# A change to a kernel

A Trainium2 kernel in raw Bass. Each change is traced through the code before it is run; then its result is given, and at the end why.

## The inputs

From the reference program:

~~~python
kernel_name = 'mk_gnn_resnorm_d1_gnn_r8_120e50'
_drawn_inputs = setup_inputs
def setup_inputs(seed: int=0):
    np.random.seed(seed)
    _w = jnp.asarray
    def _rec_inputs():
        import jax
        import jax.numpy as jnp
        _gk = jax.random.key(seed)
        x = -0.000202 + 1 * jax.random.normal(jax.random.fold_in(_gk, 1), (6250, 128), jnp.float32)
        src = jax.random.randint(jax.random.fold_in(_gk, 2), (100000,), 0, 6250, jnp.int32)
        dst = jnp.minimum((6250 * jax.random.uniform(jax.random.fold_in(_gk, 3), (100000,)) ** 2.0).astype(jnp.int32), 49999)
        _o = jnp.argsort(dst, stable=True)
        src = src[_o]
        dst = dst[_o]
        edge_attr_128 = -8.16379e-05 + 0.999858 * jax.random.normal(jax.random.fold_in(_gk, 12), (100000, 128), jnp.float32)
        return (x, src, dst, edge_attr_128)
    x, src, dst, edge_attr_128 = _rec_inputs()
    def _L0_gnn_setup():
        import jax, jax.numpy as jnp
        import numpy as np
        N, E, D = (6250, 100000, 128)
        SLOPE = 0.2
        key = jax.random.key(seed)
        ks = jax.random.split(key, 8)
        x = jax.random.normal(ks[0], (N, D), dtype=jnp.float32)
        alpha = jax.random.normal(ks[1], (E, D), dtype=jnp.float32)
        Wl = jax.random.normal(ks[2], (D, D), dtype=jnp.float32) / np.sqrt(D).astype(np.float32)
        bl = jax.random.normal(ks[3], (D,), dtype=jnp.float32) * 0.01
        Wr = jax.random.normal(ks[4], (D, D), dtype=jnp.float32) / np.sqrt(D).astype(np.float32)
        br = jax.random.normal(ks[5], (D,), dtype=jnp.float32) * 0.01
        src = jax.random.randint(ks[6], (E,), 0, N, dtype=jnp.int64)
        dst = jax.random.randint(ks[7], (E,), 0, N, dtype=jnp.int64)
        return {'x': x, 'alpha': alpha, 'Wl': Wl, 'bl': bl, 'Wr': Wr, 'br': br, 'src': src, 'dst': dst}
    _L0_gnn_all = _L0_gnn_setup()
    _L0_gnn_in = {k: v for k, v in _L0_gnn_all.items() if k in ('Wl', 'bl', 'Wr', 'br')}
    del _L0_gnn_all
    return {'x': x, 'src': src, 'dst': dst, 'edge_attr_128': edge_attr_128, 'L0_gnn_Wl': _L0_gnn_in['Wl'], 'L0_gnn_bl': _L0_gnn_in['bl'], 'L0_gnn_Wr': _L0_gnn_in['Wr'], 'L0_gnn_br': _L0_gnn_in['br']}
def setup_inputs(seed=0):
    import zlib
    import numpy as np
    out = dict(_drawn_inputs(seed))
    spreads = {}
    factors = {'L0_gnn_bl': 8.0, 'L0_gnn_br': 8.0}
    for name, (base, spread) in spreads.items():
        noise = np.random.default_rng([zlib.crc32(name.encode()), seed]).standard_normal(out[name].shape)
        drawn = base * np.exp(spread * noise) if base else spread * noise
        out[name] = jnp.asarray(drawn.astype(out[name].dtype))
    for name, factor in factors.items():
        out[name] = (out[name] * factor).astype(out[name].dtype)
    return out
~~~

## The kernel

This version passes the check below. Parts that the changes do not touch are left out, as marked.

~~~python
def build_gnn_layer(nc, x, src, dst, edge_attr, w_left, b_left, w_right, b_right, out):
    from contextlib import ExitStack
    import concourse.bass as bass
    from concourse import mybir
    f32, i32, bf16 = mybir.dt.float32, mybir.dt.int32, mybir.dt.bfloat16
    ALU = mybir.AluOpType
    ACT = mybir.ActivationFunctionType
    EngineType = mybir.EngineType
    P = 128
    N, D = x.shape
    E = src.shape[0]
    BLOCKS = -(-N // P)
    ROWS_LAST = N - (BLOCKS - 1) * P
    WIDE = 4
    CHUNKS = -(-E // (8 * P)) * 8
    SHORT = CHUNKS * P - E
    CR, SR = CHUNKS // 8, SHORT // 8
    SPLIT = SHORT * (P - 1)
    PAIRS = CHUNKS + BLOCKS - 1
    STEPS = PAIRS // WIDE
    PR = PAIRS // 8
    GE = WIDE * P
    SLOTS = 8
    ATTRS = 5
    LINES = 7
# ... lines 26 to 28 left out
    TINY = 1.0e-15
    FAR = 16384.0
# ... lines 31 to 39 stand in the diff
    chunk_dram = nc.dram_tensor("chunk_rows", [CHUNKS, CW], i32, kind="Internal").ap()
    line_dram = nc.dram_tensor("step_lines", [STEPS, 2 * GE], bf16, kind="Internal").ap()
    ctx = ExitStack()
    with ctx:
        def sb(name, shape, dt=f32):
            return ctx.enter_context(nc.sbuf_tensor(name, shape, dt))
        def pb(name, shape=(P, 512), dt=f32):
            return ctx.enter_context(nc.psum_tensor(name, list(shape), dt))
        def sem(name):
            return ctx.enter_context(nc.semaphore(name))
        right3 = sb("right3", [P, BLOCKS * 3 * D], bf16)
        right_v = right3[:, :].rearrange("p (b j d) -> p j b d", b=BLOCKS, j=3)
        right_f = right3[:, :].bitcast(f32)
        recip = right_f[:, 0:BLOCKS * P]
        xT_all = right_f[:, BLOCKS * D // 2:].rearrange("p (b n) -> p b n", b=BLOCKS)
        acc = sb("acc", [P, 2, ACC + 4])
        x_all, hl_all = (acc[:, :, :].rearrange("p c n -> p (c n)")[:, i * BLOCKS * D:(i + 1) * BLOCKS * D]
                         .rearrange("p (b c) -> p b c", b=BLOCKS) for i in range(2))
        attr = sb("attr", [P, ATTRS, WIDE, D])
        line = sb("line", [P, LINES, 2 * GE], bf16)
# ... lines 60 to 63 left out
        away = sb("away", [P, WIDE, P])
# ... lines 65 to 67 left out
        B = sb("B", [P, 2, GE])
# ... lines 69 to 73 left out
        step_t = sb("step_t", [P, STEPS * 4], i32)
        ident = sb("ident", [P, P])
# ... lines 76 to 80 left out
        node_i = sb("node_i", [P, 1], i32)
        eight_i = sb("eight_i", [P, 8], i32)
# ... lines 83 to 89 stand in the diff
        small = sb("small", [PR, 16, 8])
        small_i = sb("small_i", [PR, 4, 8], i32)
        step_f = sb("step_f", [PR, 4, 2, 4])
# ... lines 93 to 102 stand in the diff
        attr_f, xg_f = flat(attr[:, :, :, :]), flat(xg[:, :, :, :])
        iota_i = xg_f[:, 0:PAIRS].bitcast(i32)
        iota_f = xg_f[:, 1024:1024 + PAIRS]
# ... lines 106 to 111 stand in the diff
        rel2 = B[0:PR, :, :].rearrange("p a e -> p (a e)").rearrange("p (t e) -> p t e", t=8)
        lines = s[0:PR, :, :, :].rearrange("p a i d -> p (a i d)").bitcast(bf16)\
            .rearrange("p (s h j e) -> p s h j e", s=2, h=2, j=4)
        y = attr_f[:, 0:2 * CH * D].rearrange("p (c b d) -> p c b d", c=2, b=CH)
        ps_u = [pb("ps_u0"), pb("ps_u1")]
        ps_sT = [pb("ps_sT0"), pb("ps_sT1")]
        ps_z = pb("ps_z")
        ps_w = pb("ps_w", (P, 2, 512))
# ... lines 120 to 141 stand in the diff
        rows_in = [sem(f"rows_in{i}") for i in range(SLOTS)]
        away_ok = sem("away_ok"); oh_ok = sem("oh_ok"); ohT_ok = sem("ohT_ok")
        u_ps = sem("u_ps"); v_ok = sem("v_ok"); s_ok = sem("s_ok"); sT_ps = sem("sT_ps")
        F_ok = sem("F_ok"); B_ok = sem("B_ok"); z_ok = sem("z_ok"); gap_ok = sem("gap_ok"); carried_ok = sem("carried_ok")
# ... lines 146 to 153 stand in the diff
        SURE = "the tables are counted on the chip from dst, whose values are nodes"
        def regs(engine, part, k, top):
            at = step_t[32 * part:32 * part + 1, 4 * k:4 * k + 4]
            tops = top if isinstance(top, tuple) else (top,) * 4
            loaded = nc.values_load_multi_w_load_instructions(
                at, engines=[engine], min_val=0, max_val=max(tops), skip_runtime_bounds_check_because=SURE)[1]
            return [nc.s_assert_within(a, min_val=0, max_val=b, skip_runtime_bounds_check_because=SURE)
                    for a, b in zip(loaded, tops)]
        LAST = (SPARE, BLOCKS * P, P, BLOCKS * P)
# ... lines 163 to 166 left out
        def _(sp):
            sp.dma_start(w_in[:, 0, :], w_left).then_inc(w_in_s, 16)
            sp.dma_start(w_in[:, 1, :], w_right).then_inc(w_in_s, 16)
            for c in range(CH):
                b0, b1 = c * CH, min((c + 1) * CH, BLOCKS - 1)
                if c == CH - 1:
                    sp.wait_ge(c_set, 1)
                    sp.dma_start(x_all[0:ROWS_LAST, BLOCKS - 1, :], x[(BLOCKS - 1) * P:N, :])\
                        .then_inc(x_in[c], 16)
# ... lines 176 to 187 stand in the diff
                if c == CH - 1:
                    sp.dma_start(rows_dram[last128:N, D:2 * D], hl_all[0:ROWS_LAST, BLOCKS - 1, :]).then_inc(rows_out[c], 16)
# ... lines 190 to 212 left out
            for c in range(CH):
                b0, b1 = c * CH, min((c + 1) * CH, BLOCKS - 1)
                sp.wait_ge(msg_ok, STEPS - SLOTS + 1 + c)
                if c == CH - 1:
                    sp.dma_start(xf[c][0:ROWS_LAST, CH - 1, :], x[(BLOCKS - 1) * P:N, :]).then_inc(xf_in[c], 16)
                sp.dma_start(xf[c][:, 0:b1 - b0, :],
                             x[b0 * P:b1 * P, :].rearrange("(b p) d -> p b d", p=P)).then_inc(xf_in[c], 16)
# ... lines 220 to 226 stand in the diff
                sp.dma_start(out[b0 * P:b1 * P, :].rearrange("(b p) d -> p b d", p=P),
                             y[:, c % 2, 0:b1 - b0, :]).then_inc(out_s[c % 2], 16)
            sp.wait_ge(out_s[0], 16 * 5)
            sp.wait_ge(out_s[1], 16 * 3)
        @block.gpsimd
        def _(pool):
# ... lines 233 to 236 left out
            pool.wait_ge(c_id, 1)
            nc.gpsimd.affine_select(out=ident[:, :], in_=ident[:, :], compare_op=ALU.not_equal, fill=1.0,
                                    base=0, pattern=[[-1, P]], channel_multiplier=1).then_inc(c_id, 1)
# ... lines 240 to 246 stand in the diff
                    out=pair_i[:, t, :], out_offset=None, in_=chunk_dram,
                    in_offset=bass.IndirectOffsetOnAxis(ap=chunk_at[:, t:t + 1], axis=0),
# ... lines 249 to 253 left out
            for k in range(STEPS):
                if k >= SLOTS:
                    pool.wait_ge(msg_ok, k - SLOTS + 1)
                for i in range(WIDE):
                    pool.indirect_dma_start(
# ... lines 259 to 265 stand in the diff
                nc.gpsimd.tensor_tensor(acc[:, 0, cols], acc[:, 0, cols], recip[:, cols], ALU.mult)\
                    .then_inc(near_ok, 1)
        @block.tensor
        def _(pe):
            pe.wait_ge(c_id, 2)
            pe.wait_ge(c_set, 2)
            pe.wait_ge(w_in_s, 32)
            for h in range(2):
                nc.tensor.transpose(ps_wT[:, h * D:(h + 1) * D], w_in[:, h, :], ident[:, :]).then_inc(wT_ps, 1)
            def flip(q):
                blocks = range(q * QUAD, min((q + 1) * QUAD, BLOCKS))
# ... lines 277 to 284 left out
            def left(q):
                pe.wait_ge(xT_sb, q + 1)
                if q >= 2:
                    pe.wait_ge(h_sb, q - 1)
                for i in range(min(QUAD, BLOCKS - q * QUAD)):
# ... lines 290 to 302 stand in the diff
                        for h, (k0, k1) in enumerate(((0, 512), (512, PAIRS))):
# ... lines 304 to 335 stand in the diff
            pe.wait_ge(spare_ok, 2)
            pe.wait_ge(step_in, 64)
            def opening(c):
                pe.wait_ge(xf_in[c], 16 + 16 * (c == CH - 1))
                if c == 0:
                    pe.wait_ge(v_ok, STEPS)
                if c == 1:
                    pe.wait_ge(z_ok, STEPS)
                if c == 2:
                    pe.wait_ge(e_ok, STEPS)
                if c == 3:
# ... lines 347 to 353 stand in the diff
                if has(k + 1):
                    pe.wait_ge(s_ok, k + 2)
                    if k >= 1:
                        pe.wait_ge(z_ok, k)
                    for i in range(WIDE):
                        last = nc.tensor.transpose(ps_sT[(k + 1) % 2][:, i * P:(i + 1) * P], s[:, (k + 1) % 2, i, :],
# ... lines 360 to 375 left out
                if has(k):
# ... lines 377 to 379 left out
                    for i in range(WIDE):
                        last = nc.tensor.transpose(ps_z[:, i * D:(i + 1) * D], z[:, i * P:(i + 1) * P], ident[:, :])
                    last.then_inc(z_ps, 1)
                if has(k - 1):
# ... lines 384 to 390 stand in the diff
                        pe.wait_ge(kept, k - 1)
                    for c in range(2):
                        for i in range(WIDE):
                            place = ps_w[:, c, 0:P] if i == 0 else ps_w[:, c, bass.ds(at[i], P)]
                            last = nc.tensor.matmul(place, ex[:, (k - 1) % 2, c, i, :], onehot[:, (k - 1) % 3, i, :],
                                                    start=(i == 0), stop=False, skip_group_check=True)
                    pe.wait_ge(carried_ok, k)
                    for c in range(2):
                        last = nc.tensor.matmul(ps_w[:, c, bass.ds(at[0], 1)], ident[:, :], carried[:, (k - 1) % 2, c:c + 1],
                                                start=False, stop=True, skip_group_check=True)
                    last.then_inc(sums_ps, 1)
# ... lines 402 to 408 stand in the diff
                    for i in range(n):
                        at = (c * CH + b0 + i) * P
                        last = nc.tensor.matmul(bank[:, i * D:(i + 1) * D], acc[:, 1, at:at + P],
                                                minus[:, :], start=False, stop=(i == n - 1))
# ... lines 413 to 439 stand in the diff
            def turned(q):
                n = min(QUAD, BLOCKS - q * QUAD)
                act.wait_ge(xT_ps, q + 1)
# ... lines 443 to 465 stand in the diff
            for h in range(2):
# ... lines 467 to 484 stand in the diff
                    nc.scalar.activation(gap[:, k % 2:k % 2 + 1], B[:, (k - 1) % 2, GE - 1:GE], ACT.Relu,
                                         bias=B[:, k % 2, 0:1], scale=-1.0).then_inc(gap_ok, 1)
                if has(k - 1):
                    col, new, at, rest = regs(EngineType.Activation, 3, k - 1, LAST)
# ... lines 489 to 528 left out
            def recips(c):
                cols = slice(c * CH * P, (c + 1) * CH * P)
                nc.scalar.activation(recip[:, cols], acc[:, 0, cols], ACT.Ln, bias=tiny[:, 0:1]).then_inc(log_ok, 1)
                act.wait_ge(log_ok, c + 1)
                nc.scalar.activation(recip[:, cols], recip[:, cols], ACT.Exp, scale=-1.0).then_inc(recip_ok, 1)
            act.wait_ge(rel_sb, 2)
            act.wait_ge(r3_ok, QUADS)
            act.wait_ge(step_in, 64)
# ... lines 537 to 560 stand in the diff
        def _(dve):
            n_dv = [0]
            def chained(ins):
                n_dv[0] += 1
# ... lines 565 to 571 stand in the diff
            V.memset(ones_b[:, :], 1.0)
            dve.wait_ge(c_iota, 3)
# ... lines 574 to 576 left out
            V.tensor_copy(iota_n[:, :], iota_f[:, 0:P]).then_inc(const_ok, 1)
            def block_of(dest, i_tile, source, parts):
                chained(V.tensor_scalar(i_tile[0:parts, 0, :], source, 0, None, ALU.max))
# ... lines 580 to 593 stand in the diff
            V.tensor_copy(chunk_at[:, :], chunk).then_inc(at_ok, 1)
            V.tensor_tensor(row(5), eight_f[0:PR, :], chunk, ALU.subtract)
# ... lines 596 to 599 left out
            V.scalar_tensor_tensor(out=step_f[:, 0, :, :], in0=two(chunk), scalar=float(P), in1=two(row(6)),
                                   op0=ALU.mult, op1=ALU.subtract)
            V.tensor_copy(step_f[:, 1, :, :], two(row(5)))
# ... lines 603 to 613 stand in the diff
            V.tensor_tensor(row(11), row(8), row(10), ALU.add)
# ... lines 615 to 624 left out
            V.tensor_copy(step_i[:, :, :, :], step_f[:, :, :, :]).then_inc(step_ok, 1)
            for h in range(2):
# ... lines 627 to 635 stand in the diff
                V.tensor_copy(lines[:, st, 1, :, :], rel2[:, 4 * st:4 * st + 4, :]).then_inc(lines_ok, 1)
# ... lines 637 to 664 stand in the diff
            dve.wait_ge(step_in, 64)
            for c in range(CH):
                dve.wait_ge(rows_out[c], 16 + 16 * (c == CH - 1))
# ... lines 668 to 671 left out
            def body(k):
                if has(k + 1):
                    j = (k + 1) % ATTRS
                    if k >= 0:
                        dve.wait_ge(s_ok, k + 1)
                    dve.wait_ge(attr_in[j], 64 * ((k + 1) // ATTRS + 1))
                    dve.wait_ge(u_ps, k + 2)
                    V.tensor_tensor(v[:, :], ps_u[(k + 1) % 2][:, :], attr[:, j, :, :].rearrange("p i d -> p (i d)"),
                                    ALU.mult).then_inc(v_ok, 1)
                if has(k):
                    dve.wait_ge(line_in[k % LINES], 16 * (k // LINES + 1))
                    dve.wait_ge(sT_ps, k + 1)
                    V.tensor_tensor_scan(ps_F[:, :], line[:, k % LINES, 0:GE], ps_sT[k % 2][:, :],
                                         B[:, (k - 1) % 2, GE - 1:GE], ALU.add, ALU.max).then_inc(F_ok, 1)
                if has(k + 1):
                    dve.wait_ge(v_ok, k + 2)
                    if k >= 1:
                        dve.wait_ge(sT_ps, k)
                    V.scalar_tensor_tensor(out=s[:, (k + 1) % 2, :, :].rearrange("p i d -> p (i d)"), in0=v[:, :],
                                           scalar=SLOPE, in1=v[:, :], op0=ALU.mult, op1=ALU.max).then_inc(s_ok, 1)
                if has(k):
                    dve.wait_ge(F_ok, k + 1)
                    if k >= 1:
                        dve.wait_ge(gap_ok, k)
                    V.tensor_tensor_scan(B[:, k % 2, ::-1], line[:, k % LINES, GE:0:-1], ps_F[:, ::-1], -BIG,
                                         ALU.add, ALU.max).then_inc(B_ok, 1)
                if has(k - 1):
                    dve.wait_ge(e_ok, k)
                    V.tensor_tensor(ex[:, (k - 1) % 2, 1, :, :], ex[:, (k - 1) % 2, 0, :, :],
                                    xg[:, (k - 1) % SLOTS, :, 0:D], ALU.mult).then_inc(msg_ok, 1)
                if has(k):
                    dve.wait_ge(B_ok, k + 1)
                    if k >= 1:
                        dve.wait_ge(z_ps, k)
                    V.tensor_tensor(z[:, :], ps_sT[k % 2][:, :], B[:, k % 2, :], ALU.subtract).then_inc(z_ok, 1)
                if has(k + 3):
                    dve.wait_ge(line_in[(k + 3) % LINES], 16 * ((k + 3) // LINES + 1))
                    if k >= -1:
                        dve.wait_ge(u_ps, k + 2)
                    V.tensor_scalar(onehotT[:, (k + 3) % 2, :], line[:, (k + 3) % LINES, GE:2 * GE], node_f[:, 0:1], None,
                                    ALU.is_equal).then_inc(ohT_ok, 1)
# ... lines 713 to 757 stand in the diff
    import concourse.bacc as bacc
# ... lines 759 to 770 left out
~~~

## The check

Each version is built for the chip and then run in the instruction-level simulator with its race detector on. The run must end, and the outputs must be finite and agree with the reference within bounds. A version can fail by a data race, a semaphore race, a deadlock, NaN or inf, wrong values, a read of memory that it has not written, or a refusal by the build. The simulator fills memory that was never written with NaN and refuses most reads of bytes that still belong to an earlier tile.

## Change 1, to the kernel above

~~~diff
--- before.py
+++ after.py
@@ -31,9 +31,11 @@
     CW = 2 * P + 1
     CH = 7
     QUAD = 4
+    EARLY = 5
     QUADS = -(-BLOCKS // QUAD)
     ACC = (BLOCKS + WIDE - 1) * P
     SPARE = ACC
+    READY = [min(STEPS - 1, (CH * (c + 1) + CHUNKS - 2) // WIDE + 1 - 1) for c in range(CH)]
     assert D == P and SHORT % 8 == 0 and PAIRS % 8 == 0 and BLOCKS % CH == 0
     assert CR <= P and PR <= P and ROWS_LAST < P and SPLIT + (CHUNKS - SHORT) * P == E
     rows_dram = nc.dram_tensor("gather_rows", [N, 2 * D], f32, kind="Internal").ap()
@@ -83,7 +85,8 @@
         eight_f = sb("eight_f", [P, 8])
         bias = sb("bias", [P, 2, D])
         both = sb("both", [P, D])
-        prev_dst = sb("prev_dst", [CR, 8], i32)
+        none = sb("none", [1, 1], i32)
+        minus_b = sb("minus_b", [P, P], bf16)
         eps = sb("eps", [P, 1])
         tiny = sb("tiny", [P, 1])
         chunk_at = sb("chunk_at", [PR, 8], i32)
@@ -93,10 +96,9 @@
         step_i = sb("step_i", [PR, 4, 2, 4], i32)
         stats = sb("stats", [P, CH, 6])
         mv = sb("mv", [P, 2, CH, 2])
-        std = sb("std", [P, 2, CH])
+        logs = sb("logs", [P, 2, CH])
         rstd = sb("rstd", [P, 2, CH])
         shift = sb("shift", [P, 2, CH])
-        whole = [z, v, away[:, :, :].rearrange("p i n -> p (i n)")]
         flat = lambda a: a.rearrange("p s i d -> p (s i d)")
         w_in = flat(ex[:, 0, :, :, :])[:, 0:2 * D].rearrange("p (h d) -> p h d", h=2)
         wT = flat(ex[:, 1, :, :, :])[:, 0:2 * D]
@@ -106,6 +108,8 @@
         count = xg_f[0:1, 2048:2048 + PAIRS]
         hits = xg_f[0:CR, 3072:3072 + 4 * PAIRS].bitcast(bf16).rearrange("p (j k) -> p j k", j=8)
         pair_i = attr_f[0:PR, 0:8 * CW].bitcast(i32).rearrange("p (t c) -> p t c", t=8)
+        dst_rows = line[0:CR, 2:4, :].rearrange("p s e -> p (s e)").bitcast(i32).rearrange("p (j e) -> p j e", j=8)
+        prev_dst = dst_rows[:, :, 0]
         src_f = xg_f[0:PR, 6656:7680].rearrange("p (t e) -> p t e", t=8)
         dst_f = line[0:PR, 0:2, :].rearrange("p s e -> p (s e)").bitcast(f32).rearrange("p (t e) -> p t e", t=8)
         diff = onehot[0:PR, 0:2, :, :].rearrange("p a i n -> p (a i) n")
@@ -120,22 +124,22 @@
         ps_F = pb("ps_F")
         ps_x = [ps_z, ps_F]
         ps_left = [ps_sT[0], ps_u[0]]
-        ps_right = [ps_u[1], ps_sT[1]]
+        ps_right = [ps_u[1], ps_sT[1], ps_sT[0], ps_u[0]]
         ps_wT = ps_sT[1]
         ps_count = ps_w
         ps_col = ps_u[1]
         ps_t = [ps_z, ps_F]
         ps_y = [(ps_u[0][:, :], ps_u[1][:, :]), (ps_sT[0][:, :], ps_sT[1][:, :]),
                 (ps_z[:, :], ps_F[:, :]), (ps_w[:, 0, :], ps_w[:, 1, :])]
-        c_set = sem("c_set"); c_id = sem("c_id"); c_iota = sem("c_iota"); p_set = sem("p_set"); p_in = sem("p_in"); x_out = sem("x_out"); p_ok = sem("p_ok")
+        c_set = sem("c_set"); c_id = sem("c_id"); c_iota = sem("c_iota"); p_in = sem("p_in"); x_out = sem("x_out"); none_ok = sem("none_ok")
         w_in_s = sem("w_in_s"); b_in_s = sem("b_in_s"); x_in = [sem(f"x_in{i}") for i in range(CH)]
         chunks_out = sem("chunks_out"); hits_ok = sem("hits_ok"); count_ps = sem("count_ps"); count_ok = sem("count_ok")
         col_ps = sem("col_ps"); at_ok = sem("at_ok"); pair_in = sem("pair_in"); srcf_ok = sem("srcf_ok")
         rel_ok = sem("rel_ok"); t_ps = sem("t_ps"); src_sb = sem("src_sb"); rel_sb = sem("rel_sb"); lines_ok = sem("lines_ok")
         lines_out = sem("lines_out"); step_ok = sem("step_ok"); step_in = sem("step_in")
         right_ps = sem("right_ps"); wT_ps = sem("wT_ps"); wT_sb = sem("wT_sb")
-        xT_ps = sem("xT_ps"); xT_sb = sem("xT_sb"); h_ps = sem("h_ps"); h_sb = sem("h_sb"); hr_ok = sem("hr_ok"); rem_ok = sem("rem_ok"); r1_ok = sem("r1_ok"); r2_ok = sem("r2_ok"); r3_ok = sem("r3_ok")
-        rows_out = [sem(f"rows_out{i}") for i in range(CH)]; both_ok = sem("both_ok"); dv = sem("dv"); const_ok = sem("const_ok")
+        xT_ps = sem("xT_ps"); xT_sb = sem("xT_sb"); h_ps = sem("h_ps"); h_sb = sem("h_sb"); left1_ps = sem("left1_ps"); left2_ps = sem("left2_ps"); r1_ok = sem("r1_ok"); r2_ok = sem("r2_ok"); r3_ok = sem("r3_ok")
+        rows_out = [sem(f"rows_out{i}") for i in range(CH)]; dv = sem("dv"); const_ok = sem("const_ok")
         spare_ok = sem("spare_ok")
         attr_in = [sem(f"attr_in{i}") for i in range(ATTRS)]
         line_in = [sem(f"line_in{i}") for i in range(LINES)]
@@ -146,8 +150,8 @@
         z_ps = sem("z_ps"); e_ok = sem("e_ok"); factor_ok = sem("factor_ok"); msg_ok = sem("msg_ok")
         sums_ps = sem("sums_ps"); kept = sem("kept"); rest_ok = sem("rest_ok")
         xf_in = [sem(f"xf_in{i}") for i in range(CH)]
-        ratio_ok = sem("ratio_ok"); recip_ok = sem("recip_ok"); near_ok = sem("near_ok"); log_ok = sem("log_ok"); y2_ok = sem("y2_ok"); o_ps = sem("o_ps"); shift_ok = sem("shift_ok")
-        stats_ok = sem("stats_ok"); rstd_ok = sem("rstd_ok"); y_ok = sem("y_ok"); var_ok = sem("var_ok"); std_ok = sem("std_ok")
+        ratio_ok = sem("ratio_ok"); recip_ok = sem("recip_ok"); near_ok = sem("near_ok"); log_ok = sem("log_ok"); half_ok = sem("half_ok"); num_ok = sem("num_ok"); o_ps = sem("o_ps"); shift_ok = sem("shift_ok")
+        stats_ok = sem("stats_ok"); rstd_ok = sem("rstd_ok"); y_ok = sem("y_ok"); var_ok = sem("var_ok"); logs_ok = sem("logs_ok")
         out_s = [sem("out_s0"), sem("out_s1")]
         xf = [xg[:, c, :, :].rearrange("p i d -> p (i d)")[:, 0:CH * D]
               .rearrange("p (b d) -> p b d", b=CH) for c in range(CH)]
@@ -176,12 +180,17 @@
                 sp.dma_start(x_all[:, b0:b1, :],
                              x[b0 * P:b1 * P, :].rearrange("(b p) d -> p b d", p=P)).then_inc(x_in[c], 16)
             last128 = (BLOCKS - 1) * P
+            sp.dma_start(chunk_dram[0:SHORT, 0:P], bass.AP(src.tensor, 0, [[P - 1, SHORT], [1, P]])).then_inc(chunks_out, 16)
+            sp.dma_start(chunk_dram[SHORT:CHUNKS, 0:P], src[SPLIT:E].rearrange("(c e) -> c e", e=P)).then_inc(chunks_out, 16)
+            sp.dma_start(chunk_dram[1:SHORT, P:CW], bass.AP(dst.tensor, P - 2, [[P - 1, SHORT - 1], [1, P + 1]]))\
+                .then_inc(chunks_out, 16)
+            sp.dma_start(chunk_dram[SHORT:CHUNKS, P:CW], bass.AP(dst.tensor, SPLIT - 1, [[P, CHUNKS - SHORT], [1, P + 1]]))\
+                .then_inc(chunks_out, 16)
+            sp.dma_start(chunk_dram[0:1, P + 1:CW], dst[0:P].rearrange("(a e) -> a e", a=1)).then_inc(chunks_out, 16)
+            sp.wait_ge(none_ok, 1)
+            sp.dma_start(chunk_dram[0:1, P:P + 1], none[:, :]).then_inc(chunks_out, 16)
             sp.dma_start(rows_dram[0:last128, 0:D], x[0:last128, :]).then_inc(x_out, 16)
             sp.dma_start(rows_dram[last128:N, 0:D], x[last128:N, :]).then_inc(x_out, 16)
-            sp.wait_ge(p_ok, 1)
-            sp.dma_start(chunk_dram[:, 2 * P:2 * P + 1].rearrange("(p j) a -> p j a", j=8),
-                         prev_dst[:, :].rearrange("p (j a) -> p j a", a=1),
-                         allow_slow_non_contiguous=True).then_inc(chunks_out, 16)
             for c in range(CH):
                 sp.wait_ge(h_sb, -(-CH * (c + 1) // QUAD))
                 b0, b1 = c * CH, min((c + 1) * CH, BLOCKS - 1)
@@ -220,7 +229,6 @@
             for c in range(CH):
                 b0, b1 = c * CH, min((c + 1) * CH, BLOCKS - 1)
                 sp.wait_ge(y_ok, c + 1)
-                sp.wait_ge(y2_ok, c + 1)
                 if c == CH - 1:
                     sp.dma_start(out[(BLOCKS - 1) * P:N, :], y[0:ROWS_LAST, c % 2, CH - 1, :])\
                         .then_inc(out_s[c % 2], 16)
@@ -240,7 +248,8 @@
             nc.gpsimd.memset(x_all[:, BLOCKS - 1, :], 0.0).then_inc(c_set, 1)
             pool.wait_ge(c_id, 2)
             nc.gpsimd.tensor_scalar(minus[:, :], ident[:, :], -1.0, None, ALU.mult).then_inc(c_set, 1)
-            pool.wait_ge(chunks_out, 80)
+            nc.gpsimd.tensor_scalar(minus_b[:, :], ident[:, :], -1.0, None, ALU.mult).then_inc(c_set, 1)
+            pool.wait_ge(chunks_out, 96)
             pool.wait_ge(at_ok, 1)
             for t in range(8):
                 pool.indirect_dma_start(
@@ -259,7 +268,7 @@
                         out=xg[:, k % SLOTS, i, :], out_offset=None, in_=rows_dram,
                         in_offset=bass.IndirectOffsetOnAxis(ap=srcT[:, k * WIDE + i:k * WIDE + i + 1], axis=0),
                     ).then_inc(rows_in[k % SLOTS], 16)
-            for c in range(CH):
+            for c in range(EARLY):
                 cols = slice(c * CH * P, (c + 1) * CH * P)
                 pool.wait_ge(recip_ok, c + 1)
                 nc.gpsimd.tensor_tensor(acc[:, 1, cols], acc[:, 1, cols], recip[:, cols], ALU.mult)
@@ -290,13 +299,32 @@
                     last = nc.tensor.matmul(ps_left[q % 2][:, i * D:(i + 1) * D], xT_all[:, q * QUAD + i, :],
                                             wT[:, 0:D], start=True, stop=True)
                 last.then_inc(h_ps, 1)
+            def right(q):
+                if q == 0:
+                    pe.wait_ge(at_ok, 1)
+                if q == 2:
+                    pe.wait_ge(h_sb, QUADS)
+                if q >= 4:
+                    pe.wait_ge(r3_ok, q - 3)
+                for i in range(min(QUAD, BLOCKS - q * QUAD)):
+                    last = nc.tensor.matmul(ps_right[q % 4][:, i * D:(i + 1) * D], xT_all[:, q * QUAD + i, :],
+                                            wT[:, D:2 * D], start=True, stop=True, skip_group_check=True)
+                last.then_inc(right_ps, 1)
+            def less(q, j, done):
+                n = min(QUAD, BLOCKS - q * QUAD)
+                nc.tensor.matmul(ps_right[q % 4][:, 0:n * D], minus_b[:, :], right_v[:, j, q * QUAD:q * QUAD + n, :],
+                                 start=False, stop=True, skip_group_check=True).then_inc(done, 1)
+            def across(tile, t0, bank):
+                for t in range(4):
+                    last = nc.tensor.transpose(bank[:, t * PR:(t + 1) * PR], tile[:, t0 + t, :], ident[0:PR, 0:PR])
+                last.then_inc(t_ps, 1)
             flip(0)
             pe.wait_ge(wT_sb, 1)
             for q in range(QUADS):
                 if q + 1 < QUADS:
                     flip(q + 1)
                 left(q)
-                if q == 1:
+                if q == 2:
                     pe.wait_ge(const_ok, 1)
                     for j in range(8):
                         pe.wait_ge(hits_ok, j + 1)
@@ -304,32 +332,33 @@
                             last = nc.tensor.matmul(ps_count[0:1, h, 0:k1 - k0], ones_b[0:CR, :], hits[:, j, k0:k1],
                                                     start=(j == 0), stop=(j == 7))
                     last.then_inc(count_ps, 1)
-                if q == 2:
+                if q == 3:
                     pe.wait_ge(count_ok, 2)
                     for t in range(8):
                         last = nc.tensor.matmul(ps_col[0:PR, t:t + 1], count.rearrange("a (p t) -> a p t", t=8)[:, :, t],
                                                 ones[0:1, :], start=True, stop=True)
                     last.then_inc(col_ps, 1)
-            def across(n, tile, t0, bank):
-                for t in range(4):
-                    last = nc.tensor.transpose(bank[:, t * PR:(t + 1) * PR], tile[:, t0 + t, :], ident[0:PR, 0:PR])
-                last.then_inc(t_ps, 1)
+            right(0)
+            right(1)
             pe.wait_ge(xT_sb, QUADS)
             pe.wait_ge(srcf_ok, 1)
-            across(0, src_f, 0, ps_t[0])
-            across(1, src_f, 4, ps_t[1])
+            across(src_f, 0, ps_t[0])
+            across(src_f, 4, ps_t[1])
+            for q in range(2, QUADS + 2):
+                if q < QUADS:
+                    right(q)
+                if q >= 3:
+                    pe.wait_ge(r2_ok, q - 2)
+                    less(q - 3, 1, left2_ps)
+                if 2 <= q < QUADS + 2:
+                    pe.wait_ge(r1_ok, q - 1)
+                    less(q - 2, 0, left1_ps)
+            pe.wait_ge(r2_ok, QUADS)
+            less(QUADS - 1, 1, left2_ps)
             pe.wait_ge(rel_ok, 1)
-            pe.wait_ge(src_sb, 1)
-            across(2, rel2, 0, ps_t[0])
             pe.wait_ge(src_sb, 2)
-            across(3, rel2, 4, ps_t[1])
-            for q in range(QUADS):
-                if q >= 2:
-                    pe.wait_ge(hr_ok, q - 1)
-                for i in range(min(QUAD, BLOCKS - q * QUAD)):
-                    last = nc.tensor.matmul(ps_right[q % 2][:, i * D:(i + 1) * D], xT_all[:, q * QUAD + i, :],
-                                            wT[:, D:2 * D], start=True, stop=True)
-                last.then_inc(right_ps, 1)
+            across(rel2, 0, ps_t[0])
+            across(rel2, 4, ps_t[1])
             pe.wait_ge(h_sb, QUADS)
             pe.wait_ge(r3_ok, QUADS)
             pe.wait_ge(rel_sb, 2)
@@ -347,7 +376,6 @@
                     pe.wait_ge(kept, STEPS)
                 if c >= 4:
                     pe.wait_ge(y_ok, c - 3)
-                    pe.wait_ge(y2_ok, c - 3)
                 for bank, b0, n in zip(ps_y[c % 4], (0, QUAD), (QUAD, CH - QUAD)):
                     nc.tensor.matmul(bank[:, 0:n * D], ident[:, :], xf[c][:, b0:b0 + n, :], start=True, stop=False)
             def body(k):
@@ -384,7 +412,6 @@
                     at = regs(EngineType.PE, 2, k - 1, (WIDE - 1) * P)
                     if k == STEPS:
                         opening(0)
-                        opening(1)
                     pe.wait_ge(oh_ok, k)
                     pe.wait_ge(msg_ok, k)
                     if k >= 2:
@@ -402,7 +429,9 @@
             for k in range(-2, STEPS + 1):
                 body(k)
             for c in range(CH):
-                if c >= 2:
+                if c + 1 < CH and c + 1 < 4:
+                    opening(c + 1)
+                if c >= 4:
                     opening(c)
                 pe.wait_ge(ratio_ok, c + 1)
                 for bank, b0, n in zip(ps_y[c % 4], (0, QUAD), (QUAD, CH - QUAD)):
@@ -413,27 +442,19 @@
                 last.then_inc(o_ps, 1)
         @block.scalar
         def _(act):
-            act.wait_ge(p_set, 1)
-            wide = lambda offset, parts, each: bass.AP(dst.tensor, offset, [[8 * each, parts], [each, 8], [1, 1]])
-            cell = lambda a: a.rearrange("p (j a) -> p j a", a=1)
-            for r0, r1 in ((0, 32), (32, SR)):
-                act.dma_start(cell(prev_dst[r0:r1, :]), wide(8 * r0 * (P - 1), r1 - r0, P - 1),
-                              allow_slow_non_contiguous=True).then_inc(p_in, 16)
-            for r0, r1 in ((SR + 1, SR + 49), (SR + 49, CR)):
-                act.dma_start(cell(prev_dst[r0:r1, :]), wide(SPLIT + 8 * P * (r0 - SR) - 1, r1 - r0, P),
-                              allow_slow_non_contiguous=True).then_inc(p_in, 16)
-            act.dma_start(cell(prev_dst[SR:SR + 1, 1:8]), bass.AP(dst.tensor, SPLIT + P - 1, [[1, 1], [P, 7], [1, 1]]),
-                          allow_slow_non_contiguous=True).then_inc(p_in, 16)
-            act.dma_start(prev_dst[SR:SR + 1, 0:1], dst[SPLIT:SPLIT + 1].rearrange("(a b) -> a b", a=1))\
+            for r0, r1 in ((1, 33), (33, SR)):
+                act.dma_start(dst_rows[r0:r1, :, 0:P - 1], bass.AP(dst.tensor, 8 * r0 * (P - 1) - 1,
+                                                                  [[8 * (P - 1), r1 - r0], [P - 1, 8], [1, P - 1]]))\
+                    .then_inc(p_in, 16)
+            for r0, r1 in ((SR, SR + 48), (SR + 48, CR)):
+                act.dma_start(dst_rows[r0:r1, :, :].rearrange("p j e -> p (j e)"),
+                              bass.AP(dst.tensor, SPLIT + 8 * P * (r0 - SR) - 1, [[8 * P, r1 - r0], [1, 8 * P]]))\
+                    .then_inc(p_in, 16)
+            act.dma_start(dst_rows[0:1, 1:8, 0:P - 1], bass.AP(dst.tensor, P - 2, [[1, 1], [P - 1, 7], [1, P - 1]]))\
                 .then_inc(p_in, 16)
             for h, b_in in ((0, b_left), (1, b_right)):
                 act.dma_start(bias[:, h, :], b_in.rearrange("(a n) -> a n", a=1).broadcast_to([P, D]))\
                     .then_inc(b_in_s, 16)
-            for h, a in ((0, src), (1, dst)):
-                act.dma_start(chunk_dram[0:SHORT, h * P:(h + 1) * P], bass.AP(a.tensor, 0, [[P - 1, SHORT], [1, P]]))\
-                    .then_inc(chunks_out, 16)
-                act.dma_start(chunk_dram[SHORT:CHUNKS, h * P:(h + 1) * P],
-                              a[SPLIT:E].rearrange("(c e) -> c e", e=P)).then_inc(chunks_out, 16)
             nc.scalar.preload_act_table_set("natural_log_exp_and_others")
             act.wait_ge(wT_ps, 2)
             nc.scalar.activation(wT, ps_wT[:, 0:2 * D], ACT.Copy).then_inc(wT_sb, 1)
@@ -443,23 +464,27 @@
                 nc.scalar.activation(xT_all[:, q * QUAD:q * QUAD + n, :],
                                      ps_x[q % 2][:, 0:n * P].rearrange("p (i n) -> p i n", i=n),
                                      ACT.Copy).then_inc(xT_sb, 1)
-            turned(0)
+            def piece(q, j, after, n_after, done):
+                n = min(QUAD, BLOCKS - q * QUAD)
+                act.wait_ge(after, n_after)
+                nc.scalar.activation(right_v[:, j, q * QUAD:q * QUAD + n, :],
+                                     ps_right[q % 4][:, 0:n * D].rearrange("p (i d) -> p i d", i=n), ACT.Copy).then_inc(done, 1)
             for q in range(QUADS):
-                if q + 1 < QUADS:
-                    turned(q + 1)
-                n = min(QUAD, BLOCKS - q * QUAD)
-                act.wait_ge(h_ps, q + 1)
-                nc.scalar.activation(hl_all[:, q * QUAD:q * QUAD + n, :],
-                                     ps_left[q % 2][:, 0:n * D].rearrange("p (i d) -> p i d", i=n),
-                                     ACT.Copy).then_inc(h_sb, 1)
-                if q == 1:
+                turned(q)
+                if q == 3:
                     act.wait_ge(count_ps, 1)
                     for h, (k0, k1) in enumerate(((0, 512), (512, PAIRS))):
                         nc.scalar.activation(count[:, k0:k1], ps_count[0:1, h, 0:k1 - k0], ACT.Copy).then_inc(count_ok, 1)
-            act.wait_ge(step_ok, 1)
-            for q in range(4):
-                act.dma_start(step_t[32 * q:32 * q + 1, :].rearrange("a (p c) -> a p c", p=PR),
-                              step_i[:, q, :, :].rearrange("p s c -> p (s c)")).then_inc(step_in, 16)
+            for q in range(QUADS + 1):
+                if q < QUADS:
+                    piece(q, 0, right_ps, q + 1, r1_ok)
+                if q >= 1:
+                    piece(q - 1, 1, left1_ps, q, r2_ok)
+                if q == 4:
+                    act.wait_ge(step_ok, 1)
+                    for i in range(4):
+                        act.dma_start(step_t[32 * i:32 * i + 1, :].rearrange("a (p c) -> a p c", p=PR),
+                                      step_i[:, i, :, :].rearrange("p s c -> p (s c)")).then_inc(step_in, 16)
             act.wait_ge(lines_ok, 9)
             act.dma_start(line_dram.rearrange("(p s) c -> p (s c)", s=2),
                           lines.rearrange("p s h j e -> p (s h j e)")).then_inc(lines_out, 16)
@@ -467,18 +492,6 @@
                 act.wait_ge(t_ps, 3 + h)
                 nc.scalar.activation(relT[:, :].rearrange("e (p t) -> e p t", t=8)[:, :, 4 * h:4 * h + 4],
                                      ps_t[h][:, 0:4 * PR].rearrange("e (t p) -> e p t", t=4), ACT.Copy).then_inc(rel_sb, 1)
-            for q in range(QUADS + 1):
-                if q < QUADS:
-                    n = min(QUAD, BLOCKS - q * QUAD)
-                    act.wait_ge(hr_ok, q + 1)
-                    nc.scalar.activation(right_v[:, 0, q * QUAD:q * QUAD + n, :],
-                                         whole[q % 3][:, 0:n * D].rearrange("p (i d) -> p i d", i=n), ACT.Copy).then_inc(r1_ok, 1)
-                if q >= 1:
-                    n = min(QUAD, BLOCKS - (q - 1) * QUAD)
-                    act.wait_ge(rem_ok, q)
-                    nc.scalar.activation(right_v[:, 1, (q - 1) * QUAD:(q - 1) * QUAD + n, :],
-                                         whole[(q - 1) % 3][:, 0:n * D].rearrange("p (i d) -> p i d", i=n), ACT.Copy)\
-                        .then_inc(r2_ok, 1)
             def body(k):
                 if has(k):
                     act.wait_ge(B_ok, k + 1)
@@ -537,24 +550,28 @@
             act.wait_ge(const_ok, 1)
             for c in range(CH):
                 act.wait_ge(rows_out[c], 16 + 16 * (c == CH - 1))
-            for k in range(-1, STEPS):
+            for k in range(-1, STEPS + 1):
                 body(k)
-            act.wait_ge(u_ps, STEPS)
-            act.wait_ge(kept, STEPS - 1)
-            recips(0)
-            recips(1)
-            body(STEPS)
-            act.wait_ge(kept, STEPS)
-            for c in range(2, CH):
-                recips(c)
+                for c in range(CH):
+                    if READY[c] == k - 1:
+                        act.wait_ge(u_ps, min(k + 1, STEPS))
+                        act.wait_ge(kept, k)
+                        recips(c)
             for c in range(CH):
                 act.wait_ge(var_ok, c + 1)
-                nc.scalar.activation(std[:, c % 2, :], mv[:, c % 2, :, 1], ACT.Sqrt, bias=eps[:, 0:1]).then_inc(std_ok, 1)
+                if c >= 2:
+                    act.wait_ge(shift_ok, c - 1)
+                nc.scalar.activation(logs[:, c % 2, :], mv[:, c % 2, :, 1], ACT.Ln, bias=eps[:, 0:1]).then_inc(logs_ok, 1)
+                act.wait_ge(logs_ok, c + 1)
+                if c >= 2:
+                    act.wait_ge(y_ok, c - 1)
+                nc.scalar.activation(rstd[:, c % 2, :], logs[:, c % 2, :], ACT.Exp, scale=-0.5).then_inc(rstd_ok, 1)
+                act.wait_ge(rstd_ok, c + 1)
                 act.wait_ge(shift_ok, c + 1)
                 if c >= 2:
                     act.wait_ge(out_s[c % 2], 16 * (c // 2))
-                for b in range(QUAD):
-                    last = nc.scalar.activation(y[:, c % 2, b, :], ps_y[c % 4][0][:, b * D:(b + 1) * D],
+                for b in range(CH):
+                    last = nc.scalar.activation(y[:, c % 2, b, :], ps_y[c % 4][b // QUAD][:, (b % QUAD) * D:(b % QUAD + 1) * D],
                                                 ACT.Identity, bias=shift[:, c % 2, b:b + 1], scale=rstd[:, c % 2, b:b + 1])
                 last.then_inc(y_ok, 1)
         @block.vector
@@ -565,7 +582,7 @@
                 ins.then_inc(dv, 1)
                 dve.wait_ge(dv, n_dv[0])
             V = nc.vector
-            V.memset(prev_dst[:, :], -1).then_inc(p_set, 1)
+            V.memset(none[:, :], -1).then_inc(none_ok, 1)
             V.memset(eps[:, :], EPS)
             V.memset(tiny[:, :], TINY)
             V.memset(ones[:, :], 1.0)
@@ -580,14 +597,22 @@
                 chained(V.tensor_scalar(i_tile[0:parts, 1, :], i_tile[0:parts, 0, :], 7, None, ALU.arith_shift_right))
                 chained(V.tensor_copy(dest, i_tile[0:parts, 1, :]))
             row = lambda i: small[:, i, :]
-            dve.wait_ge(p_in, 96)
-            V.memset(prev_dst[0:1, 0:1], -1).then_inc(p_ok, 1)
-            dve.wait_ge(p_ok, 1)
-            block_of(small[0:CR, 0, :], small_i, prev_dst[:, :], CR)
+            chained(V.memset(dst_rows[0:1, 0:1, 0:1], -1))
+            dve.wait_ge(p_in, 80)
+            block_of(small[0:CR, 0, :], small_i, prev_dst, CR)
             chained(V.tensor_tensor(small[0:CR, 1, :], eight_f[0:CR, :], small[0:CR, 0, :], ALU.add))
             for j in range(8):
                 V.tensor_scalar(hits[:, j, :], iota_f[0:CR, :], small[0:CR, 1, j:j + 1], None, ALU.is_ge)\
                     .then_inc(hits_ok, 1)
+            def left_rows(q):
+                n = min(QUAD, BLOCKS - q * QUAD)
+                dve.wait_ge(h_ps, q + 1)
+                V.tensor_tensor(hl_all[:, q * QUAD:q * QUAD + n, :], ps_left[q % 2][:, 0:n * D].rearrange("p (i d) -> p i d", i=n),
+                                both[:, None, :].broadcast_to([P, n, D]), ALU.add).then_inc(h_sb, 1)
+            dve.wait_ge(b_in_s, 32)
+            chained(V.tensor_tensor(both[:, :], bias[:, 0, :], bias[:, 1, :], ALU.add))
+            for q in range(4):
+                left_rows(q)
             chunk, first128, own = row(2), row(3), row(4)
             dve.wait_ge(col_ps, 1)
             chained(V.tensor_scalar(chunk, ps_col[0:PR, 0:8], -1.0, None, ALU.add))
@@ -603,11 +628,18 @@
             V.tensor_tensor(step_f[:, 2, :, :], two(first128), two(first128)[:, :, 0:1].broadcast_to([PR, 2, 4]),
                             ALU.subtract)
             V.tensor_scalar(step_f[:, 3, :, 3], two(first128)[:, :, 0], float(P), None, ALU.add)
+            for q in range(4, QUADS):
+                left_rows(q)
+            def third(q):
+                n = min(QUAD, BLOCKS - q * QUAD)
+                dve.wait_ge(left2_ps, q + 1)
+                V.tensor_copy(right_v[:, 2, q * QUAD:q * QUAD + n, :],
+                              ps_right[q % 4][:, 0:n * D].rearrange("p (i d) -> p i d", i=n)).then_inc(r3_ok, 1)
             dve.wait_ge(pair_in, 128)
             V.tensor_copy(src_f, pair_i[:, :, 0:P]).then_inc(srcf_ok, 1)
-            V.tensor_copy(row(8), pair_i[:, :, 2 * P])
-            V.tensor_copy(dst_f, pair_i[:, :, P:2 * P])
-            block_of(row(9), small_i, pair_i[:, :, 2 * P], PR)
+            V.tensor_copy(row(8), pair_i[:, :, P])
+            V.tensor_copy(dst_f, pair_i[:, :, P + 1:CW])
+            block_of(row(9), small_i, pair_i[:, :, P], PR)
             V.tensor_tensor(row(10), dst_f[:, :, 0], row(8), ALU.not_equal)
             chained(V.tensor_tensor(row(9), row(9), chunk, ALU.add))
             chained(V.tensor_tensor(own, row(9), eight_f[0:PR, :], ALU.is_equal))
@@ -627,9 +659,13 @@
                 dve.wait_ge(t_ps, 1 + h)
                 V.tensor_copy(srcT[:, :].rearrange("e (p t) -> e p t", t=8)[:, :, 4 * h:4 * h + 4],
                               ps_t[h][:, 0:4 * PR].rearrange("e (t p) -> e p t", t=4)).then_inc(src_sb, 1)
+            third(0)
+            third(1)
             V.tensor_tensor(diff[:, :, 1:P], dst_f[:, :, 1:P], dst_f[:, :, 0:P - 1], ALU.not_equal)
             V.tensor_scalar(diff[:, :, 0], row(12), -1.0, 1.0, ALU.mult, ALU.add)
             chained(V.tensor_tensor(rel2, dst_f, first128[:, :, None].broadcast_to([PR, 8, P]), ALU.subtract))
+            third(2)
+            third(3)
             for st in range(2):
                 V.tensor_scalar(lines[:, st, 0, :, :], diff[:, 4 * st:4 * st + 4, :], -BIG, None, ALU.mult)\
                     .then_inc(lines_ok, 1)
@@ -637,28 +673,8 @@
             dve.wait_ge(lines_ok, 4)
             V.tensor_tensor(rel2[:, :, P - 1], rel2[:, :, P - 1], row(7), ALU.add).then_inc(rel_ok, 1)
             V.memset(stats[:, :, :], 0.0).then_inc(lines_ok, 5)
-            dve.wait_ge(b_in_s, 32)
-            V.tensor_tensor(both[:, :], bias[:, 0, :], bias[:, 1, :], ALU.add).then_inc(both_ok, 1)
-            dve.wait_ge(both_ok, 1)
-            def pieces(q):
-                n = min(QUAD, BLOCKS - q * QUAD)
-                return n, whole[q % 3][:, 0:n * D].rearrange("p (i d) -> p i d", i=n), slice(q * QUAD, q * QUAD + n)
-            for q in range(QUADS + 2):
-                if q < QUADS:
-                    n, h, _ = pieces(q)
-                    dve.wait_ge(right_ps, q + 1)
-                    if q >= 3:
-                        dve.wait_ge(r3_ok, q - 2)
-                    V.tensor_tensor(h, ps_right[q % 2][:, 0:n * D].rearrange("p (i d) -> p i d", i=n),
-                                    both[:, None, :].broadcast_to([P, n, D]), ALU.add).then_inc(hr_ok, 1)
-                if 1 <= q <= QUADS:
-                    n, h, at = pieces(q - 1)
-                    dve.wait_ge(r1_ok, q)
-                    V.tensor_tensor(h, h, right_v[:, 0, at, :], ALU.subtract).then_inc(rem_ok, 1)
-                if q >= 2:
-                    n, h, at = pieces(q - 2)
-                    dve.wait_ge(r2_ok, q - 1)
-                    V.tensor_tensor(right_v[:, 2, at, :], h, right_v[:, 1, at, :], ALU.subtract).then_inc(r3_ok, 1)
+            for q in range(4, QUADS):
+                third(q)
             dve.wait_ge(t_ps, 4)
             dve.wait_ge(lines_out, 16)
             chained(V.memset(B[:, 1, GE - 1:GE], -BIG))
@@ -713,45 +729,43 @@
             for k in range(-3, STEPS + 1):
                 body(k)
             def ratio(c):
-                if c < CH:
-                    cols = slice(c * CH * P, (c + 1) * CH * P)
+                cols = slice(c * CH * P, (c + 1) * CH * P)
+                if c < EARLY:
                     dve.wait_ge(near_ok, c + 1)
-                    V.scalar_tensor_tensor(out=acc[:, 1, cols], in0=acc[:, 0, cols], scalar=-2.0, in1=acc[:, 1, cols],
-                                           op0=ALU.add, op1=ALU.mult).then_inc(ratio_ok, 1)
+                else:
+                    dve.wait_ge(recip_ok, c + 1)
+                    V.tensor_tensor(acc[:, 0, cols], acc[:, 0, cols], recip[:, cols], ALU.mult)
+                    V.tensor_tensor(acc[:, 1, cols], acc[:, 1, cols], recip[:, cols], ALU.mult).then_inc(num_ok, 1)
+                    dve.wait_ge(num_ok, c - EARLY + 1)
+                V.scalar_tensor_tensor(out=acc[:, 1, cols], in0=acc[:, 0, cols], scalar=-2.0, in1=acc[:, 1, cols],
+                                       op0=ALU.add, op1=ALU.mult).then_inc(ratio_ok, 1)
+            def shifted(c):
+                dve.wait_ge(rstd_ok, c + 1)
+                if c >= 2:
+                    dve.wait_ge(y_ok, c - 1)
+                V.scalar_tensor_tensor(out=shift[:, c % 2, :], in0=mv[:, c % 2, :, 0], scalar=-1.0,
+                                       in1=rstd[:, c % 2, :], op0=ALU.mult, op1=ALU.mult).then_inc(shift_ok, 1)
             ratio(0)
             ratio(1)
-            for c in range(CH + 1):
-                if c < CH:
-                    dve.wait_ge(o_ps, c + 1)
-                    if c >= 1:
-                        dve.wait_ge(var_ok, c)
-                    for b in range(CH):
-                        last = V.bn_stats(stats[:, b, :], ps_y[c % 4][b // QUAD][:, (b % QUAD) * D:(b % QUAD + 1) * D])
-                    last.then_inc(stats_ok, 1)
+            for c in range(CH):
+                dve.wait_ge(o_ps, c + 1)
+                if c >= 1:
+                    dve.wait_ge(var_ok, c)
+                for b in range(CH):
+                    last = V.bn_stats(stats[:, b, :], ps_y[c % 4][b // QUAD][:, (b % QUAD) * D:(b % QUAD + 1) * D])
+                last.then_inc(stats_ok, 1)
+                if c + 2 < CH:
                     ratio(c + 2)
-                    dve.wait_ge(stats_ok, c + 1)
-                    if c >= 2:
-                        dve.wait_ge(y_ok, c - 1)
-                        dve.wait_ge(y2_ok, c - 1)
-                    for b in range(CH):
-                        last = V.bn_aggr(mv[:, c % 2, b, :], stats[:, b, :])
-                    last.then_inc(var_ok, 1)
                 if c >= 1:
-                    h = (c - 1) % 2
-                    dve.wait_ge(std_ok, c)
-                    if c >= 3:
-                        dve.wait_ge(y_ok, c - 2)
-                    V.reciprocal(rstd[:, h, :], std[:, h, :]).then_inc(rstd_ok, 1)
-                    dve.wait_ge(rstd_ok, c)
-                    V.scalar_tensor_tensor(out=shift[:, h, :], in0=mv[:, h, :, 0], scalar=-1.0,
-                                           in1=rstd[:, h, :], op0=ALU.mult, op1=ALU.mult).then_inc(shift_ok, 1)
-                    dve.wait_ge(shift_ok, c)
-                    if c >= 3:
-                        dve.wait_ge(out_s[h], 16 * ((c - 1) // 2))
-                    for b in range(QUAD, CH):
-                        last = V.tensor_scalar(y[:, h, b, :], ps_y[(c - 1) % 4][1][:, (b - QUAD) * D:(b - QUAD + 1) * D],
-                                               rstd[:, h, b:b + 1], shift[:, h, b:b + 1], ALU.mult, ALU.add)
-                    last.then_inc(y2_ok, 1)
+                    shifted(c - 1)
+                dve.wait_ge(stats_ok, c + 1)
+                if c >= 2:
+                    dve.wait_ge(logs_ok, c - 1)
+                    dve.wait_ge(shift_ok, c - 1)
+                for b in range(CH):
+                    last = V.bn_aggr(mv[:, c % 2, b, :], stats[:, b, :])
+                last.then_inc(var_ok, 1)
+            shifted(CH - 1)
 _OUTS = [((6250, 128), "float32")]
 def kernel(x, src, dst, edge_attr_128, L0_gnn_Wl, L0_gnn_bl, L0_gnn_Wr, L0_gnn_br):
     import numpy as np
~~~

### Trace

1. Hunks in order.
   - Constants `EARLY = 5` and `READY` are added.
   - `prev_dst` becomes a view of `dst_rows` in `line[0:CR, 2:4]`. New tiles are `none`, `minus_b` and `logs`; `whole` and `std` go.
   - `ps_right` grows from two banks to four.
   - Semaphores are renamed or added: `none_ok`, `left1_ps`, `left2_ps`, `half_ok`, `num_ok`, `logs_ok`.
   - SP writes `chunk_dram` in six DMAs with the layout src, prev, dst.
   - Pool writes `minus_b` and waits for 96; its tail loop shortens to five.
   - PE gets `right(q)` and `less(q, j, done)`, and the count and column steps move to q=2 and q=3.
   - ACT gets `piece`, loses the left copy, runs `recips` by `READY`, and takes rstd from Ln and Exp.
   - DVE gets `left_rows`, `third`, a new `ratio` and `shifted`.

2. Sizes. CHUNKS=784, SHORT=352, CR=98, SR=44, SPLIT=44704, PAIRS=832, STEPS=208, PR=104, BLOCKS=49, QUADS=13, CW=257.

3. Chunk tables. Row 1 of `[1:SHORT, P:CW]` starts at dst[126], one before the chunk start 127. The long rows start at 44703, and the last element is 44703+431*128+128=99999, in bounds. Row 0 is filled by two DMAs at columns 128 and 129..256. Six DMAs give 96, matching `pool.wait_ge(chunks_out, 96)`. DVE reads prev at column P and dst at P+1:CW, which agrees with the layout.

4. `prev_dst`. Two line slots hold 4096 bytes, which is 8x128 int32. Short rows 1..43 read from 8*r*127-1, long rows from SPLIT+1024*(r-44)-1 and end at 99999, row 0 j=1..7 from 126. Cell [0,0,0] is set to -1 under `chained`. Five DMAs give 80, the awaited value. Only column 0 is read, and every cell of it is written.

5. Could the left path block? PE at q=2 runs left(2), which needs `h_sb` 1, then waits for the hits. DVE issues all hits before `left_rows(0)`, so both arrive. At q=3 left(3) needs `h_sb` 2, then `count_ok` 2. ACT gives that after turned(3), and flip(3) was issued at q=2. DVE takes `left_rows` 0..3 before `col_ps`, and left(3) precedes the column matmuls. After `at_ok`, `left_rows(4)` and the rest follow. No cycle. Moving both biases to the left rows leaves the logits unchanged, and messages read only `xg[..., 0:D]`.

6. Could `piece` overwrite `xT_all` that `right` still needs? Block b of `right_v` fills f32 192b..192b+191; xT block m starts at 3136+128m. After right(q), 4(q+1) blocks are consumed. At q=11 writes end at 9216, reaching half of xT block 47; 48 are consumed. At q=12 all 49 are consumed. The wait `act.wait_ge(after, n_after)` on `right_ps` q+1 is enough.

7. Could the right pipeline block? PE at q=2 issues right(2) after `h_sb` 13, then less(0,0) after `r1_ok` 1; at q=3 right(3), less(0,1), less(1,0); at q=4 right(4) waits `r3_ok` 1. DVE's third(0) comes after both `src_sb` copies, whose transposes PE issued before the loop, and needs `left2_ps` 1 from q=3. Middle trip: at q=8 right(8) needs third(4), after `rel_ok`, which waits on nothing later in PE. Last: less(12,1) needs `r2_ok` 13, and ACT's last trip gives it. It drains.

8. What do the bits hold when `less` accumulates? `right(0)` runs four matmuls into bank `ps_u[1]`, columns 0..127, 128..255, 256..383 and 384..511, each with `start=True`. The Trainium skill's PSUM page states that a first matmul clears the written-bits of the whole 2 KiB bank on the quadrants written, not just its own columns. After i=3 only columns 384..511 have the bit set. The data of i=0..2 stays, with clear bits.

9. Consequence. `piece(0, 0)` reads correct data r and stores a = bf16(r). Then `less(0, 0)` multiplies `minus_b` by a with `start=False` over 0:512. Where the bit is clear it overwrites, so columns 0..383 hold -a, not r-a. Now all bits are set. `piece(0, 1)` stores -a. `less(0, 1)` adds +a, giving 0, and `third(0)` stores 0. The three pieces sum to a-a+0=0 for blocks 0..2; block 3 is right.

10. Extent. This repeats for q=0..11; q=12 has one block and is right. So 36 of 49 blocks get a zero right projection. Does the checker's model clear bank-wide? The passing body relies on it: `ps_w` gets `start=(i == 0)` on columns 0:P only, while the other i write at `bass.ds(at[i], P)`, up to 384..511. Without a bank-wide clear, sums left by earlier steps would be added there. The simulator follows these bits, and `skip_group_check=True` removes its complaint about groups.

11. Effect. The logits come from u, gathered left plus right of the destination, before the leaky slope (`SLOPE`) and multiplied by `attr`. Dropping the right term before a nonlinearity changes the softmax weights per edge. The values stay finite and visibly off.

12. `minus_b`: PE waits `c_set` 2 only, while `minus_b` is the third increment printed. The only later link is Pool's pair DMAs, through `pair_in` and `srcf_ok`. Issue of those DMAs comes after the `minus_b` instruction, but issue is not completion. Lines 233 to 236 are left out, so another increment there is not visible. This ordering is weak and a race report is possible, though in time the write is long finished.

13. Tail. `READY` is 197, 199, 200, 202, 204, 206, 207. `recips(0)` runs at k=198 after `kept` 198 and covers f32 0..895, right blocks 0..4. Pairs from step 199 on have blocks of at least 13, so their reads lie above. DVE's ratio(5) multiplies, increments `num_ok` and waits for it. Pool's columns are the first five groups only.

14. Norm. ACT's y(c) waits `shift_ok` c+1; DVE gives it in trip c+1 after `o_ps` c+2, and for the last group after the loop. PE's opening(c+1) needs `y_ok` c-2 for c+1>=4, already given. `mv`, `rstd` and `logs` halves are held by `logs_ok`, `shift_ok` and `y_ok`. Exp(-0.5*Ln(var+eps)) equals the reciprocal root. No cycle.

15. Weighing. The bank-wide clear in `right` followed by accumulation in `less` spoils the result on every schedule. The `minus_b` wait is a possible race that would be met earlier if reported. The forecast is wrong values, with a data race second.

Verdict before the run: it gives wrong values (chance of passing: 6 in 100).

### Result

The version failed with a data race.

~~~text
RaceCondition: Single-core race (core 0)
READ(minus_b) without proper synchronization with prior op WRITE(minus_b) which is Pool instruction #13, but this READ is only synchronized with Pool instructions through #12.
Prior Instruction I-6980 :  PL TensorScalarPtr out=[dt.bfloat16@minus_b_set:[[128, 128], [1, 128]]] in=[dt.float32@ident_set:[[128, 128], [1, 128]], -1] op0=AluOpType.mult reverse0=False op1=AluOpType.bypass reverse1=False apply_transpose=False is_tensor_scalar_addr=False is_scalar_tensor_tensor=False is_tensor_tensor_scan=False negate_second_output=False  update:S[c_set]++1
Current Instruction I-9940 :  PE Matmult wait:S[r1_ok]>=1 out=[dt.float32@ps_u1_set:[[512, 128], [1, 512]]] in=[dt.bfloat16@right3_set:[[18816, 128], [384, 4], [1, 128]], dt.bfloat16@minus_b_set:[[128, 128], [1, 128]]] start_tensor_calc=False stop_tensor_calc=True tile_size=(128, 128) tile_position=(0, 0)  update:S[left1_ps]++1
~~~

## Trying a fix

Step 12 names this: PE's `less(0, 0)` reads `minus_b`, Pool instruction #13, while PE is synchronized only through #12. The wait must become `c_set` 3. Steps 8 and 9 name the masked fault: `right` needs `start=True` only on its first matmul per bank.

~~~diff
--- before.py
+++ after.py
@@ -278,5 +278,5 @@
         def _(pe):
             pe.wait_ge(c_id, 2)
-            pe.wait_ge(c_set, 2)
+            pe.wait_ge(c_set, 3)
             pe.wait_ge(w_in_s, 32)
             for h in range(2):
@@ -309,5 +309,5 @@
                 for i in range(min(QUAD, BLOCKS - q * QUAD)):
                     last = nc.tensor.matmul(ps_right[q % 4][:, i * D:(i + 1) * D], xT_all[:, q * QUAD + i, :],
-                                            wT[:, D:2 * D], start=True, stop=True, skip_group_check=True)
+                                            wT[:, D:2 * D], start=(i == 0), stop=True, skip_group_check=True)
                 last.then_inc(right_ps, 1)
             def less(q, j, done):
~~~

Count 3 on `c_set` includes the `minus_b` write, and Pool reaches it without any wait on PE's later work. With one clear per bank, each later block overwrites its clear columns and leaves the bits set, so `less` subtracts from the real projection. The remaining risk is a second race that the first one hid, in `piece`, in the early `recips` or in the tail, or a `c_set` increment in a left-out line. A pass is likelier than not. Chance of passing: 76 in 100.

The patched version passed the check.

The run confirms that both hunks together pass the check; no chip ran the patched version, and no run tested the `start=(i == 0)` hunk alone, so its need rests on the bank-wide clear rule. The patch cures the race. "The wait must become `c_set` 3" is too strong: a wait for 3 just before the first `less` would do, while the patched place also holds the first transposes and `left` rows until `minus_b` is written.

## Why change 1 failed

A count on a shared semaphore covers only the increments that it reaches. Before the change `minus` was the last constant that PE took from `c_set`, so a wait for 2 covered every one. `less(0, 0)` also waits for `r1_ok` at 1, which `piece` on ScalarE gives and which does not cover Pool's write of `minus_b`. The third increment rides on the write itself and in the printed lines needs only `c_id`, so waiting for it adds no cycle; the patched run also ended.

On a chip the outcome of the race is unclear. The Trainium skill's GPSIMD page says consecutive Pool instructions are no barrier between Q7 cores. Yet gather DMAs, DVE casts and transposes lie between, so stale bytes are unlikely (not run).

The four `start=True` matmuls in one bank, followed by `less`, are a separate fault by the skill's PSUM page. No run showed its effect on the output, because the race stopped the only run that had it.

The trace in hindsight. Step 12 found the pair and the count: "PE waits `c_set` 2 only, while `minus_b` is the third increment". It then called the ordering "weak", let elapsed time stand for order, and offered hidden lines as a doubt. Another `c_set` increment in them could not help, because it would let a wait for 2 pass sooner.

The printed `less` has no other wait on Pool's write, and step 12 had itself said that issue is not completion. That was enough to expect the report.

Step 15 went wrong in the ranking. It put wrong values first, although it said itself that the race "would be met earlier if reported", and outputs are compared only after a run that ends.

Step 4 has a slip: the long `dst_rows` end at index 99998, not 99999, since the last row starts at 98975 and holds 1024 values.

Steps 8 to 10 follow the PSUM page on the bank-wide clear, and the count of 36 blocks stands. The patched version passes with a single clear per bank, which agrees with them but does not test the old flags.

To carry over. When a producer gains one more increment on a shared semaphore, recount every consumer's threshold against the write it newly reads. For the race detector, a later DMA's completion from the same Pool queue does not stand in for that write's own increment, unless Pool waited for the write, or executed an explicit drain, before it issued the DMA.
